# DVE work on per-edge data in the fast path: PSUM ledger reads and first-layer dot products

A Trainium2 kernel in raw Bass, reviewed for correctness before it was run.

## The reference

~~~python
import numpy as np
import jax
import jax.numpy as jnp
def _softmax(x, axis=-1):
    return jax.nn.softmax(x, axis=axis)
def _gelu(x):
    return jax.nn.gelu(x, approximate=True)
def _silu(x):
    return jax.nn.silu(x)
def _sigmoid(x):
    return jax.nn.sigmoid(x)
def _layernorm(x, axis=-1, eps=1e-05):
    m = jnp.mean(x, axis=axis, keepdims=True)
    v = jnp.var(x, axis=axis, keepdims=True)
    return (x - m) / jnp.sqrt(v + eps)
def _scatter_add(tgt, idx, src, axis=0):
    return tgt.at[idx].add(src)
def _segment_sum(src, seg, n):
    return jax.ops.segment_sum(src, seg, n)
kernel_name = 'mk_adj_preln_d2_adj_r2_2c888b'
def setup_inputs(seed: int=0):
    np.random.seed(seed)
    _w = jnp.asarray
    def _rec_inputs():
        import jax
        import jax.numpy as jnp
        _gk = jax.random.key(seed)
        x = -0.001003 + 1 * jax.random.normal(jax.random.fold_in(_gk, 1), (6144, 128), jnp.float32)
        _a = jax.random.bernoulli(jax.random.fold_in(_gk, 2), 0.000325521, (6144, 6144))
        adj = _a.astype(jnp.int32)
        return (x, adj)
    x, adj = _rec_inputs()
    def _L0_gnn_setup():
        import jax, jax.numpy as jnp
        import numpy as np
        M = 6144
        N = 6144
        D = 128
        TEMPERATURE = 0.07
        NEG_PAD = jnp.float32(-2 ** 32 + 1)
        key = jax.random.key(seed)
        k1, k2, k3, k4 = jax.random.split(key, 4)
        xx_anchor = jax.random.normal(k1, (M, D), dtype=jnp.float32)
        inp = jax.random.normal(k2, (N, D), dtype=jnp.float32)
        adj = (jax.random.uniform(k3, (M, N)) < 0.002).astype(jnp.int32)
        limit = jnp.sqrt(6.0 / (D + D)).astype(jnp.float32)
        weight = jax.random.uniform(k4, (D, D), minval=-limit, maxval=limit, dtype=jnp.float32)
        return {'xx_anchor': xx_anchor, 'input': inp, 'adj': adj, 'weight': weight}
    _L0_gnn_all = _L0_gnn_setup()
    _L0_gnn_in = {k: v for k, v in _L0_gnn_all.items() if k in ('input', 'weight')}
    del _L0_gnn_all
    def _L1_gnn_setup():
        import jax, jax.numpy as jnp
        import numpy as np
        N = 4096
        IN = 128
        OUT = 128
        THR = 0.0001
        ALPHA = 0.2
        NEG = -1000000000.0
        key = jax.random.key(seed)
        k1, k2, k3, k4 = jax.random.split(key, 4)
        inp = jax.random.normal(k1, (N, IN), jnp.float32)
        W = jax.random.normal(k2, (IN, OUT), jnp.float32) * (1.414 * np.sqrt(2.0 / (IN + OUT)))
        a = jax.random.normal(k3, (2 * OUT, 1), jnp.float32) * (1.414 * np.sqrt(2.0 / (2 * OUT + 1)))
        adj = jax.random.randint(k4, (N, N), 0, 2, jnp.int32)
        return {'input': inp, 'W': W, 'a': a, 'adj': adj, 'M': N}
    _L1_gnn_all = _L1_gnn_setup()
    _L1_gnn_in = {k: v for k, v in _L1_gnn_all.items() if k in ('W', 'a')}
    del _L1_gnn_all
    return {'x': x, 'adj': adj, 'L0_gnn_input': _L0_gnn_in['input'], 'L0_gnn_weight': _L0_gnn_in['weight'], 'L1_gnn_W': _L1_gnn_in['W'], 'L1_gnn_a': _L1_gnn_in['a']}
def reference(x, adj, L0_gnn_input, L0_gnn_weight, L1_gnn_W, L1_gnn_a):
    import jax
    import jax.numpy as jnp
    def _L0_gnn_ref(xx_anchor, input, adj, weight):
        import jax, jax.numpy as jnp
        import numpy as np
        M = 6144
        N = 6144
        D = 128
        TEMPERATURE = 0.07
        NEG_PAD = jnp.float32(-2 ** 32 + 1)
        anchor_adj = jnp.einsum('md,de,ne->mn', xx_anchor, weight, input)
        scores = jnp.where(adj > 0, anchor_adj, NEG_PAD)
        atten = jax.nn.softmax(scores / TEMPERATURE, axis=1)
        return atten @ input
    def _L1_gnn_ref(input, W, a, adj, M):
        import jax, jax.numpy as jnp
        import numpy as np
        N = 4096
        IN = 128
        OUT = 128
        THR = 0.0001
        ALPHA = 0.2
        NEG = -1000000000.0
        h = input @ W
        a_src = a[:OUT, 0]
        a_dst = a[OUT:, 0]
        e = jax.nn.leaky_relu((h[:M] @ a_src)[:, None] + (h @ a_dst)[None, :], negative_slope=ALPHA)
        valid = (adj[:M] > 0) & (h.sum(axis=1) != 0)[None, :]
        att = jax.nn.softmax(jnp.where(valid, e, NEG), axis=1)
        att = jnp.where(valid, att, 0.0)
        L = valid.sum(axis=1).astype(h.dtype)
        top = att.max(axis=1)
        attention = jnp.where(att >= THR, att, 0.0) * L[:, None]
        attention = jnp.where((top > THR)[:, None], attention, 0.0)
        h_prime = attention @ h
        return jax.nn.elu(h[:M] + h_prime)
    h = jnp.maximum(_layernorm(x, axis=-1), 0.0)
    x = x + _L0_gnn_ref(h, L0_gnn_input, adj, L0_gnn_weight)
    h = jnp.maximum(_layernorm(x, axis=-1), 0.0)
    x = x + _L1_gnn_ref(h, L1_gnn_W, L1_gnn_a, adj, 6144)
    return x
_drawn_inputs = setup_inputs
def setup_inputs(seed=0):
    import zlib
    import numpy as np
    out = dict(_drawn_inputs(seed))
    spreads = {}
    factors = {}
    for name, (base, spread) in spreads.items():
        noise = np.random.default_rng([zlib.crc32(name.encode()), seed]).standard_normal(out[name].shape)
        drawn = base * np.exp(spread * noise) if base else spread * noise
        out[name] = jnp.asarray(drawn.astype(out[name].dtype))
    for name, factor in factors.items():
        out[name] = (out[name] * factor).astype(out[name].dtype)
    return out
~~~

## The kernel before

This version passed the check below.

Parts that the change does not touch are left out, as marked.

~~~python
import concourse.bass as bass
from concourse import mybir
import itertools
from contextlib import ExitStack
F32 = mybir.dt.float32
BF16 = mybir.dt.bfloat16
I32 = mybir.dt.int32
U32 = mybir.dt.uint32
U8 = mybir.dt.uint8
F8 = mybir.dt.float8e4
ALU = mybir.AluOpType
ACT = mybir.ActivationFunctionType
AX = mybir.AxisListType.X
P = 128
EPS = 1e-5
TEMPERATURE = 0.07
NEG_PAD = float(-2 ** 32 + 1)
NEG = -1000000000.0
THR = 0.0001
ALPHA = 0.2
RSQRT_SEED = float(0x5F3759DF)
LIMIT = 0
# ... lines 23 to 44 left out
def dense_path(nc, x, adj, inp, w0, w1, a, out):
    N, D = x.shape
    T = N // P
    C = 512
    NC = N // C
    Q = C // P
# ... lines 51 to 54 left out
    with ExitStack() as ctx:
        def sb(name, shape, dt=F32):
            return ctx.enter_context(nc.sbuf_tensor("d_" + name, shape, dt))
        def sem(name):
            return ctx.enter_context(nc.semaphore("d_" + name))
# ... lines 60 to 94 left out
        def pb(name):
            return ctx.enter_context(nc.psum_tensor("d_" + name, [P, C], F32))
# ... lines 97 to 159 left out
        def attention(layer):
# ... lines 161 to 170 left out
            with nc.Block() as block:
# ... lines 172 to 187 left out
                def _(dve):
                    link = Chain(dve, chain)
                    with dve.Fori(0, T) as t:
# ... lines 191 to 196 left out
                        else:
                            link(nc.vector.scalar_tensor_tensor(mask[:], adj_sb[:], 0.0, col_valid[:],
                                                                ALU.is_gt, ALU.mult, accum_out=n_valid[:]))
                        dve.sem_inc(adj_used, 1)
                        dve.wait_ge(filled, t + 1)
# ... lines 202 to 219 left out
                        else:
                            link(last)
                        link(nc.vector.reduce_max(row_max[:], scores[:], AX))
                        nc.vector.tensor_scalar(scores[:], scores[:], row_max[:], None,
                                                ALU.subtract).then_inc(centred, 1)
# ... lines 225 to 227 left out
                        if layer:
                            link(nc.vector.tensor_scalar(scores[:], scores[:], recip[:], None, ALU.mult))
                            link(nc.vector.tensor_tensor(scores[:], scores[:], mask[:], ALU.mult))
                            link(nc.vector.reduce_max(top[:], scores[:], AX))
                            link(nc.vector.scalar_tensor_tensor(factor[:], top[:], THR, n_valid[:], ALU.is_gt, ALU.mult))
                            link(nc.vector.scalar_tensor_tensor(scores[:], scores[:], THR, scores[:],
# ... lines 234 to 249 left out
                def _(act):
                    with act.Fori(0, T) as t:
# ... lines 252 to 257 left out
                        nc.scalar.activation(scores[:], scores[:], ACT.Exp, bias=zero_c[:],
                                             scale=1.0 if layer else 1.0 / TEMPERATURE,
                                             accum_out=row_sum[:]).then_inc(exp_r, 1)
                        for c in range(NC):
                            act.wait_ge(turned, t * NC + (c + 1))
# ... lines 263 to 358 left out
def fast_path(nc, x, adj, inp, w0, w1, a, out, overflow):
    N, D = x.shape
    T = N // P
    B = 4
    SIZES = [B] * (T // B)
    PART = 16
    NB = len(SIZES)
    FROM = [sum(SIZES[:b]) for b in range(NB)]
    FOLD = 512
    BLOCKS = N // FOLD
    G = 3
    THIRD = N // G
    TB = THIRD // FOLD
    RING = 4
    QUARTERS = 4
    NKEY = QUARTERS * 8
    LEVELS = 3
    SLOTS = 16
    BG = B * G
    LW = 2 * SLOTS + 1
    LP = LW + 1
    FEW = 4
    REC = D + 3
    BIAS_E = 127
    FAR = 1e30
    KEY_BITS = 9
    SMALL = 448
    PIECES = 3
    RW = PIECES * SLOTS
    GAP = 512.0
    Q = 8
    NQ = T // Q
    QG = Q * G
    PK = 3 * PIECES + 1
    inp_v = inp.rearrange("(p t) d -> p t d", p=P)
    a_v = a.rearrange("(k d) o -> d (k o)", k=2)
    tables = [nc.dram_tensor(f"table{g}", [THIRD, REC], F32, kind="Internal").ap() for g in range(G)]
    def rows_of(tensor, b, start=0):
        t0, size = FROM[b] - start, SIZES[b]
        return tensor[t0 * P:(t0 + size) * P, :].rearrange("(p j) d -> p j d", j=size)
    def table_of(b):
        g = FROM[b] * P // THIRD
        return rows_of(tables[g], b, g * THIRD // P)
    def last_of(g):
        return max(b for b in range(NB) if FROM[b] * P < (g + 1) * THIRD)
    ctx = ExitStack()
    with ctx:
        def sb(name, shape, dt=F32):
            return ctx.enter_context(nc.sbuf_tensor(name, shape, dt))
        def sem(name):
            return ctx.enter_context(nc.semaphore(name))
        def bank(name):
            return ctx.enter_context(nc.psum_tensor(name, [P, 512], F32))
        x_all = sb("x_all", [P, T, D])
        E0 = sb("E0", [P, T, REC])
        arena = sb("arena", [P, 2 * T * REC])
        inp_sb = E0[:].rearrange("p t c -> p (t c)")[:, 0:T * D].rearrange("p (t d) -> p t d", d=D)
        ring = arena[:, 0:RING * THIRD].bitcast(I32).rearrange("p (r c) -> p r c", r=RING)
        sign = arena[:, RING * THIRD:RING * THIRD * 3 // 2].bitcast(BF16).rearrange("p (r c) -> p r c", r=RING)
        E = [E0[:]] + [arena[:, i * T * REC:(i + 1) * T * REC].rearrange("p (t c) -> p t c", c=REC) for i in range(2)]
        X_late = arena[:, T * REC:T * REC + BG * D].rearrange("p (e d) -> p e d", d=D)
        R_all = sb("R_all", [P, T * G, P], F8)
        RT_all = sb("RT_all", [P, T * G, P], F8)
        ohs_all = sb("ohs_all", [P, T * G, SLOTS], BF16)
        idx_all = sb("idx_all", [P, T * G], U32)
        idx_near = sb("idx_near", [P, T, G], U32)
        src_all = sb("src_all", [P, T])
        pen_all = sb("pen_all", [P, T, SLOTS], BF16)
        empty_all = sb("empty_all", [P, T])
        keys = sb("keys", [P, 2, B, QUARTERS, 8], I32)
        cand = sb("cand", [P, B, LEVELS, NKEY])
        lists = sb("lists", [P, B, SLOTS])
        lists3 = sb("lists3", [P, 2, B, G, LP], BF16)
        code_f = sb("code_f", [P, B * NKEY])
        col_i = sb("col_i", [P, B * NKEY], I32)
        col_f = sb("col_f", [P, B * NKEY])
        exp_i = sb("exp_i", [P, B * NKEY], I32)
        top_i = sb("top_i", [P, B * NKEY], I32)
        above = sb("above", [P, G, B, SLOTS])
        cum = sb("cum", [P, G + 1, B])
        deg = sb("deg", [P, B, G], BF16)
        over_rest = sb("over_rest", [P, B * NKEY])
        over_key = sb("over_key", [P, B * QUARTERS])
        over_list = sb("over_list", [P, B])
        over_end = sb("over_end", [P, BG])
        over = sb("over", [P, 4])
        over1 = sb("over1", [P, 1])
        below = sb("below", [P, BG, P], BF16)
        led = sb("led", [P, BG, LW])
        pick = sb("pick", [P, BG, 2, SLOTS])
        idx_f = sb("idx_f", [P, BG])
        spare_row = sb("spare_row", [P, B, G])
        no_edge = sb("no_edge", [P, BG])
        X = sb("X", [P, 2, BG, D])
        mean_w = sb("mean_w", [P, B, D])
        g_r = sb("g_r", [P, B, D])
        g3 = sb("g3", [P, PIECES, B, D], BF16)
        hx = sb("hx", [P, B, D])
        hx_t = sb("hx_t", [P, B, P])
        hid = sb("hid", [P, B, D])
        hid_t = sb("hid_t", [P, B, P])
        RTp = sb("RTp", [P, BG, P])
        s_e = sb("s_e", [P, 2, BG])
        s_w = sb("s_w", [P, BG])
        s3 = sb("s3", [P, BG, PIECES], BF16)
        pick3 = sb("pick3", [P, BG, PIECES, SLOTS], BF16)
        sc = sb("sc", [P, B, SLOTS])
        ex = sb("ex", [P, B, SLOTS])
        mi = sb("mi", [P, B, 2])
        mi_w = sb("mi_w", [P, B, 2])
        mi3 = sb("mi3", [P, B, PIECES, 2], BF16)
        mie = sb("mie", [P, BG, 2])
        d_e = sb("d_e", [P, BG])
        x_e = sb("x_e", [P, BG])
        p_e = sb("p_e", [P, BG])
        stats = sb("stats", [P, PART, 6])
        mv = sb("mv", [P, B, 2])
        var = sb("var", [P, B])
        rstd = sb("rstd", [P, B])
        shift = sb("shift", [P, B])
        half_var = sb("half_var", [P, B])
        newton = sb("newton", [P, B])
        mv_x = sb("mv_x", [P, PART, 2])
        var_x = sb("var_x", [P, PART])
        half_x = sb("half_x", [P, PART])
        newton_x = sb("newton_x", [P, PART])
        rstd_x = sb("rstd_x", [P, T])
        shift_x = sb("shift_x", [P, T])
        hs = sb("hs", [P, 2, B, REC])
        hs_b = hs[:].rearrange("p q b c -> p (q b c)").bitcast(BF16).rearrange("p (q b c) -> p q b c", q=2, b=B)
        cap = sb("cap", [P, B])
        dst_w = sb("dst_w", [P, B])
        ident = sb("ident", [P, P])
        step_of = sb("step_of", [P, P], BF16)
        ones = sb("ones", [P, P])
        inp_sum = sb("inp_sum", [P, D])
        tri_lt = sb("tri_lt", [P, P], BF16)
        tri_le = sb("tri_le", [P, P], BF16)
        bits = sb("bits", [P, BLOCKS, P], BF16)
        key_one = sb("key_one", [P, P], BF16)
        key_add = sb("key_add", [P, FOLD], BF16)
        iota_b = sb("iota_b", [P, P], BF16)
        slot_of = sb("slot_of", [P, BG, SLOTS], BF16)
        half_c = sb("half_c", [P, 1])
        zero_c = sb("zero_c", [P, 1])
# ... lines 504 to 508 left out
        K = [bank("K0"), bank("K1")]
        SA, SB = bank("SA"), bank("SB")
        G0, G1 = bank("G0"), bank("G1")
        W0, W1 = bank("W0"), bank("W1")
        def spread_bank(t):
            return [G0, G1, W0, G0][t]
        def one_hot_bank(k):
# ... lines 516 to 524 left out
        signed, folded, keys_used = sem("signed"), sem("folded"), sem("keys_used")
        deg_r, pref_r, R_r, lists_r, lists_kept = sem("deg_r"), sem("pref_r"), sem("R_r"), sem("lists_r"), sem("lists_kept")
        idx_r = sem("idx_r")
        X_r = [sem(f"X_r{b}") for b in range(NB)]
# ... lines 529 to 543 left out
        def tiles(b):
            return bass.ds(FROM[b], SIZES[b])
        def edges(b):
            return bass.ds(FROM[b] * G, SIZES[b] * G)
        def wait(eng, s, value):
            if value > 0:
                eng.wait_ge(s, value)
        def x_of(b):
            return X_late if b == NB - 1 else X[:, b % 2]
        def att_of(b):
            return {NB - 2: K[1], NB - 1: K[0]}.get(b, W1)
        def small_of(b):
            return SA[:, SMALL:SMALL + 3 * SIZES[b]]
        def cols(bank_, b):
            return bank_[:, 0:SIZES[b] * D].rearrange("p (b m) -> p b m", m=D)
# ... lines 559 to 571 left out
        sm = code_f[:, 112:112 + B]
        sc2, vm2, ex2 = (cand_w[:, i * Q * SLOTS:(i + 1) * Q * SLOTS].rearrange("p (t s) -> p t s", s=SLOTS)
                         for i in range(3))
        pk, pk_w = (above_w[:, i * Q * 3:(i + 1) * Q * 3].rearrange("p (t k) -> p t k", k=3) for i in range(2))
# ... lines 576 to 580 left out
        RPARTS = [sum((SIZES[k] * G + 3) // 4 for k in range(b)) for b in range(NB + 1)]
        def parts_of(b):
            return RPARTS[b + 1] - RPARTS[b]
        S2 = [W0, W1]
        S3 = [SA, SB]
        att2 = [K[0], K[1], G0, G1]
        def halves(j):
# ... lines 588 to 594 left out
        with nc.Block() as block:
# ... lines 596 to 641 left out
            def _(pool):
# ... lines 643 to 678 left out
                pool.iota(spare_row[:], pattern=[[1, B], [THIRD, G]], base=1, channel_multiplier=15,
                          allow_small_or_imprecise_dtypes=True)
                pool.iota(slot_of[:], pattern=[[0, BG], [-1, SLOTS]], base=0, channel_multiplier=1,
                          allow_small_or_imprecise_dtypes=True).then_inc(pool_const, 1)
                pool.wait_ge(pool_const, 1)
                link.reset()
                def neighbours(b, first, last):
# ... lines 686 to 688 left out
                    for e in range(first, last):
                        at = FROM[b] * G + e
                        pool.indirect_dma_start(
                            out=x_of(b)[:, e, :], out_offset=None, in_=inp,
                            in_offset=bass.IndirectOffsetOnAxis(ap=idx_all[:, at:at + 1], axis=0)
                        ).then_inc(X_r[b], 16)
                def scale_mean(b):
# ... lines 696 to 698 left out
                    size = SIZES[b]
                    link(pool.tensor_tensor(mean_w[:, 0:size], mean_b[:].unsqueeze(1).broadcast_to([P, size, D]),
                                            empty_all[:, tiles(b)].unsqueeze(2).broadcast_to([P, size, D]), ALU.mult))
                def add_mean(b):
                    pool.wait_ge(hx_r, b + 1)
# ... lines 704 to 720 left out
                EARLY = 8
# ... lines 722 to 874 left out
            def _(dve):
# ... lines 876 to 880 left out
                dve.wait_ge(init_r, 1)
                tt, ts, stt = nc.vector.tensor_tensor, nc.vector.tensor_scalar, nc.vector.scalar_tensor_tensor
                copy = nc.vector.tensor_copy
                link = Chain(dve, chain)
# ... lines 885 to 891 left out
                def decode(b):
                    q, size = b % 2, SIZES[b]
                    w = size * NKEY
                    dve.wait_ge(keys_used, FROM[b] + size)
                    kk = keys[:, q, 0:size].rearrange("p b q e -> p (b q e)")
                    copy(code_f[:, 0:w], kk)
                    worst = over_key[:, 0:size * QUARTERS].rearrange("p (b q) -> p b q", q=QUARTERS)
                    tt(worst, worst, keys[:, q, 0:size, :, 7], ALU.max)
                    link(ts(col_i[:, 0:w], kk, FOLD - 1, None, ALU.bitwise_and))
                    link(ts(col_f[:, 0:w], col_i[:, 0:w], float(1 - (BIAS_E + KEY_BITS) * FOLD), None, ALU.add))
                    for level in range(LEVELS):
                        ts(exp_i[:, 0:w], code_f[:, 0:w].bitcast(I32), 23, None, ALU.logical_shift_right)
                        link(ts(top_i[:, 0:w], code_f[:, 0:w].bitcast(I32), 0x7F800000, None, ALU.bitwise_and))
                        stt(cand[:, 0:size, level, :], exp_i[:, 0:w].rearrange("p (b e) -> p b e", b=size), float(FOLD),
                            col_f[:, 0:w].rearrange("p (b e) -> p b e", b=size), ALU.mult, ALU.add)
                        link(tt(code_f[:, 0:w], code_f[:, 0:w], top_i[:, 0:w].bitcast(F32), ALU.subtract))
                    tt(over_rest[:, 0:w], over_rest[:, 0:w], code_f[:, 0:w], ALU.max)
                def list_columns(b):
                    q, size = b % 2, SIZES[b]
                    for t in range(size):
                        last = nc.vector.max(lists[:, t, 0:8], cand[:, t].rearrange("p l e -> p (l e)"))
                    link(last)
                    for t in range(size):
                        last = nc.vector.match_replace(cand[:, t].rearrange("p l e -> p (l e)"), lists[:, t, 0:8],
                                                       cand[:, t].rearrange("p l e -> p (l e)"), -FAR)
                    link(last)
                    for t in range(size):
                        last = nc.vector.max(lists[:, t, 8:16], cand[:, t].rearrange("p l e -> p (l e)"))
                    link(last)
                    for g in range(G):
                        last = ts(above[:, g, 0:size], lists[:, 0:size], float(g * THIRD), None, ALU.is_gt)
                    link(last)
                    link(nc.vector.reduce_sum(cum[:, 0:G, 0:size], above[:, :, 0:size], AX))
                    tt(deg[:, 0:size].rearrange("p b g -> p g b"), cum[:, 0:G, 0:size], cum[:, 1:G + 1, 0:size], ALU.subtract
                       ).then_inc(deg_r, 1)
                def spread_lists(b):
                    q, size = b % 2, SIZES[b]
                    ts(pen_all[:, tiles(b), :], above[:, 0, 0:size], -1.0, FAR, ALU.add, ALU.mult)
                    tt(over_list[:, 0:size], over_list[:, 0:size], lists[:, 0:size, SLOTS - 1], ALU.max)
                    ts(empty_all[:, tiles(b)], cum[:, 0, 0:size], 0.0, None, ALU.is_equal).then_inc(empty_r, 1)
                    per_third = lists[:, 0:size].unsqueeze(2).broadcast_to([P, size, G, SLOTS])
                    link(copy(lists3[:, q, 0:size, :, 0:SLOTS], per_third))
                    link(tt(lists3[:, q, 0:size, :, SLOTS:2 * SLOTS], per_third, lists3[:, q, 0:size, :, 0:SLOTS],
                            ALU.subtract))
                def ends_of_rows(b):
                    q, size = b % 2, SIZES[b]
                    n_e = size * G
                    dve.wait_ge(pref_r, b + 1)
                    tt(below[:, 0:n_e], iota_b[:].unsqueeze(1).broadcast_to([P, n_e, P]),
                       SA[:, BG:BG + n_e].unsqueeze(2).broadcast_to([P, n_e, P]), ALU.is_lt).then_inc(below_r, 1)
                    tt(lists3[:, q, 0:size, :, 2 * SLOTS].rearrange("p b g -> p g b"),
                       SA[:, 0:n_e].rearrange("p (b g) -> p g b", g=G), cum[:, 1:G + 1, 0:size], ALU.subtract)
                    tt(over_end[:, 0:n_e], over_end[:, 0:n_e], SA[:, BG:BG + n_e], ALU.max).then_inc(lists3_r, 1)
                def columns_of_edges(b):
                    size = SIZES[b]
                    n_e = size * G
                    dve.wait_ge(lists_r, b + 1)
                    copy(led[:, 0:n_e], SA[:, 0:n_e * LW].rearrange("p (e c) -> p e c", c=LW)).then_inc(lists_kept, 1)
                    dve.wait_ge(lists_kept, b + 1)
                    link(tt(ohs_all[:, edges(b), :], slot_of[:, 0:n_e],
                            led[:, 0:n_e, 2 * SLOTS:2 * SLOTS + 1].broadcast_to([P, n_e, SLOTS]), ALU.is_equal))
                    link(tt(pick[:, 0:n_e], ohs_all[:, edges(b), :].unsqueeze(2).broadcast_to([P, n_e, 2, SLOTS]),
                            led[:, 0:n_e, 0:2 * SLOTS].rearrange("p e (c s) -> p e c s", c=2), ALU.mult))
                    link(nc.vector.reduce_sum(idx_f[:, 0:n_e], pick[:, 0:n_e].rearrange("p e c s -> p e (c s)"), AX))
                    link(stt(no_edge[:, 0:n_e], idx_f[:, 0:n_e], 0.0,
                             spare_row[:, 0:size].rearrange("p b g -> p (b g)"), ALU.is_equal, ALU.mult))
                    link(tt(idx_f[:, 0:n_e], idx_f[:, 0:n_e], no_edge[:, 0:n_e], ALU.add))
                    ts(idx_all[:, edges(b)], idx_f[:, 0:n_e], -1.0, None, ALU.add)
                    for g in range(G):
                        last = ts(idx_near[:, tiles(b), g], idx_f[:, 0:n_e].rearrange("p (b g) -> p b g", g=G)[:, :, g],
                                  float(g * THIRD + 1), float(-g * THIRD - 1), ALU.max, ALU.add)
                    last.then_inc(idx_r, 1)
                def record(b):
                    q, size = b % 2, SIZES[b]
                    dve.wait_ge(h_r, b + 1)
                    part = small_of(b).rearrange("p (b c) -> p b c", c=3)
                    copy(src_all[:, tiles(b)], part[:, :, 0])
                    link(ts(cap[:, 0:size], part[:, :, 2], 0.0, 2 * FAR, ALU.not_equal, ALU.mult))
                    dve.wait_ge(h_kept, b + 1)
                    dst = hs[:, q, 0:size, D + 2]
                    pieces = hs_b[:, q, 0:size]
                    link(stt(dst, cap[:, 0:size], -FAR, part[:, :, 1], ALU.add, ALU.min))
                    link(copy(pieces[:, :, 2 * D], dst))
                    link(tt(dst_w[:, 0:size], dst, pieces[:, :, 2 * D], ALU.subtract))
                    link(copy(pieces[:, :, 2 * D + 1], dst_w[:, 0:size]))
                    tt(pieces[:, :, 2 * D + 2], dst_w[:, 0:size], pieces[:, :, 2 * D + 1], ALU.subtract).then_inc(rec_r, 1)
                def score(b):
                    n_e = SIZES[b] * G
                    dve.wait_ge(X_r[b], n_e * 16)
                    for t in range(SIZES[b]):
                        dve.wait_ge(spread_r, FROM[b] + t + 1)
                        prod = spread_bank(t)[:, 0:G * P].rearrange("p (g d) -> p g d", g=G)
                        link(tt(prod, prod, x_of(b)[:, t * G:(t + 1) * G, :], ALU.mult))
                        last = nc.vector.reduce_sum(s_e[:, b % 2, t * G:(t + 1) * G], prod, AX)
                        last.then_inc(spread_used, 1)
                def pieces_of_scores(b):
                    n_e = SIZES[b] * G
                    s, parts = s_e[:, b % 2, 0:n_e], s3[:, 0:n_e]
                    dve.wait_ge(spread_used, FROM[b] + SIZES[b])
                    link(copy(parts[:, :, 0], s))
                    link(tt(s_w[:, 0:n_e], s, parts[:, :, 0], ALU.subtract))
                    link(copy(parts[:, :, 1], s_w[:, 0:n_e]))
                    link(tt(parts[:, :, 2], s_w[:, 0:n_e], parts[:, :, 1], ALU.subtract))
                    tt(pick3[:, 0:n_e], ohs_all[:, edges(b), :].unsqueeze(2).broadcast_to([P, n_e, PIECES, SLOTS]),
                       parts.unsqueeze(3).broadcast_to([P, n_e, PIECES, SLOTS]), ALU.mult).then_inc(so_r, 1)
                def split_g(b):
                    size = SIZES[b]
                    dve.wait_ge(g_high, b + 1)
                    link(tt(g_r[:, 0:size], cols(W0, b), g3[:, 0, 0:size], ALU.subtract))
                    link(copy(g3[:, 1, 0:size], g_r[:, 0:size]))
                    tt(g3[:, 2, 0:size], g_r[:, 0:size], g3[:, 1, 0:size], ALU.subtract).then_inc(g3_r, 1)
                def centre(b):
                    size = SIZES[b]
                    score_, top = sc[:, 0:size], mi[:, 0:size, 0]
                    dve.wait_ge(rows_r, b + 1)
                    link(nc.vector.reduce_sum(score_, SB[:, 0:size * RW].rearrange("p (b c s) -> p b s c", b=size, c=PIECES), AX))
                    link(tt(score_, score_, pen_all[:, tiles(b), :], ALU.add))
                    link(nc.vector.reduce_max(top, score_, AX))
                    tt(score_, score_, mi[:, 0:size, 0:1].broadcast_to([P, size, SLOTS]), ALU.subtract).then_inc(centred, 1)
                def normalise(b):
                    size = SIZES[b]
                    parts = mi3[:, 0:size]
                    dve.wait_ge(ex_r, b + 1)
                    link(nc.vector.reduce_sum(sm[:, 0:size], ex[:, 0:size], AX))
                    link(nc.vector.reciprocal(mi[:, 0:size, 1], sm[:, 0:size]))
                    link(copy(parts[:, :, 0, :], mi[:, 0:size]))
                    link(tt(mi_w[:, 0:size], mi[:, 0:size], parts[:, :, 0, :], ALU.subtract))
                    link(copy(parts[:, :, 1, :], mi_w[:, 0:size]))
                    tt(parts[:, :, 2, :], mi_w[:, 0:size], parts[:, :, 1, :], ALU.subtract).then_inc(p_r, 1)
                def differences(b):
                    n_e = SIZES[b] * G
                    dve.wait_ge(pe_r, b + 1)
                    link(nc.vector.reduce_sum(
                        mie[:, 0:n_e], SB[:, B * RW:B * RW + n_e * 2 * PIECES].rearrange("p (e c k) -> p e k c", c=PIECES, k=2),
                        AX))
                    tt(d_e[:, 0:n_e], s_e[:, b % 2, 0:n_e], mie[:, 0:n_e, 0], ALU.subtract).then_inc(d_r, 1)
                def shares(b):
                    n_e = SIZES[b] * G
                    dve.wait_ge(exp_e_r, b + 1)
                    link(tt(p_e[:, 0:n_e], x_e[:, 0:n_e], mie[:, 0:n_e, 1], ALU.mult))
                    wait(dve, att_r, b)
                    tt(RTp[:, 0:n_e], RT_all[:, edges(b), :], p_e[:, 0:n_e].unsqueeze(2).broadcast_to([P, n_e, P]), ALU.mult
                       ).then_inc(RTp_r, 1)
                def rsqrt_of(rstd_, var_, half_, newton_):
                    link(ts(rstd_.bitcast(I32), var_.bitcast(I32), -0.5, RSQRT_SEED, ALU.mult, ALU.add))
                    for _ in range(3):
                        link(tt(newton_, rstd_, rstd_, ALU.mult))
                        link(tt(newton_, newton_, half_, ALU.mult))
                        link(stt(rstd_, newton_, 1.5, rstd_, ALU.add, ALU.mult))
                def norms_of_x(k):
                    part = bass.ds(k * PART, PART)
# ... lines 1043 to 1050 left out
                    rsqrt_of(rstd_x[:, part], var_x[:], half_x[:], newton_x[:])
                    stt(shift_x[:, part], mv_x[:, :, 0], -1.0, rstd_x[:, part], ALU.mult, ALU.mult).then_inc(ln_x_r, 1)
                def add_attention(b):
                    dve.wait_ge(mean_added, b + 1)
# ... lines 1055 to 1062 left out
                def norms(b):
# ... lines 1064 to 1066 left out
                    rsqrt_of(rstd[:], var[:], half_var[:], newton[:])
                    stt(shift[:], mv[:, :, 0], -1.0, rstd[:], ALU.mult, ALU.mult).then_inc(ln_r, 1)
                for n in range(NB + 5):
                    b1, b2, b3, b4 = n - 1, n - 2, n - 3, n - 4
# ... lines 1071 to 1112 left out
                    if n == 0:
                        dve.wait_ge(inp_loaded, 16)
                        nc.vector.reduce_sum(inp_sum[:], inp_sb.rearrange("p t d -> p d t"), AX).then_inc(inp_summed, 1)
                    if 0 <= b2 < NB:
                        differences(b2)
                    link.step()
                    link.reset()
                nc.vector.reduce_max(over[:, 0:1], over_rest[:], AX)
                nc.vector.reduce_max(over[:, 1:2], over_key[:], AX)
                nc.vector.reduce_max(over[:, 2:3], over_list[:], AX)
                link(nc.vector.reduce_max(over[:, 3:4], over_end[:], AX))
                ts(over[:, 0:1], over[:, 0:1], float(FOLD), None, ALU.is_ge)
                ts(over[:, 1:2], over[:, 1:2], float(FOLD), None, ALU.is_ge)
                ts(over[:, 2:3], over[:, 2:3], 0.0, None, ALU.is_gt)
                link(ts(over[:, 3:4], over[:, 3:4], float(P), None, ALU.is_gt))
                nc.vector.reduce_sum(over1[:], over[:], AX).then_inc(over_r, 1)
                dve.wait_ge(over_sum, 1)
                copy(overflow[0:1, 0:1], SB[0:1, 511:512])
                def take(i):
                    for g in range(G):
                        dve.wait_ge(E_r[g][i], Q * 16)
                        pieces = E[g][:, rows8(i), D:D + 2].bitcast(BF16)[:, :, 0:PIECES]
                        last = tt(sel[i % 2][:, :, g], ohs_all[:, edges8(i), :].rearrange("p (t g) s -> p t g s", g=G)[:, :, g, :]
                                  .unsqueeze(2).broadcast_to([P, Q, PIECES, SLOTS]),
                                  pieces.unsqueeze(3).broadcast_to([P, Q, PIECES, SLOTS]), ALU.mult)
                    last.then_inc(take_r, 1)
                    dve.wait_ge(take_r, i + 1)
                def centre2(i):
                    dve.wait_ge(rows2_r, i + 1)
                    link(nc.vector.reduce_sum(sc2, S2[i % 2][:, 0:Q * RW].rearrange("p (t c s) -> p t s c", t=Q, c=PIECES), AX))
                    link(tt(sc2, sc2, src_all[:, rows8(i)].unsqueeze(2).broadcast_to([P, Q, SLOTS]), ALU.add))
                    link(stt(sc2, sc2, ALPHA, sc2, ALU.mult, ALU.max))
                    link(tt(sc2, sc2, pen_all[:, rows8(i), :], ALU.add))
                    copy(pk[:, :, 0], src_all[:, rows8(i)])
                    ts(vm2, sc2, -0.1 * FAR, None, ALU.is_gt)
                    link(nc.vector.reduce_max(pk[:, :, 1], sc2, AX))
                    tt(sc2, sc2, pk[:, :, 1:2].broadcast_to([P, Q, SLOTS]), ALU.subtract).then_inc(cen2, 1)
                    nc.vector.reduce_sum(nval, vm2, AX)
                def norm2(i):
                    dve.wait_ge(ex2_r, i + 1)
                    link(nc.vector.reduce_sum(sm2, ex2, AX))
                    link(nc.vector.reciprocal(pk[:, :, 2], sm2))
                    pieces = pk3[:, :, 0:3 * PIECES].rearrange("p t (c k) -> p t c k", k=3)
                    stt(pk3[:, :, PK - 1], pk[:, :, 2], THR, nval, ALU.is_gt, ALU.mult)
                    link(copy(pieces[:, :, 0, :], pk))
                    link(tt(pk_w, pk, pieces[:, :, 0, :], ALU.subtract))
# ... lines 1159 to 1162 left out
                def differences2(i):
                    dve.wait_ge(shares2_r, i + 1)
                    link(nc.vector.reduce_sum(
                        m3, spread_shares(i)[:, :, 0:3 * PIECES].rearrange("p e (c k) -> p e k c", k=3), AX))
                    m = m3.rearrange("p (t g) k -> p t g k", g=G)
                    for g in range(G):
                        last = tt(u_e[:, :, g], E[g][:, rows8(i), D + 2], m[:, :, g, 0], ALU.add)
                    link(last)
                    link(stt(u_e, u_e, ALPHA, u_e, ALU.mult, ALU.max))
                    link(tt(u_e, u_e, m[:, :, :, 1], ALU.subtract))
                    ts(u_e, u_e, 0.0, None, ALU.min).then_inc(d2_r, 1)
                def weights2(i):
                    dve.wait_ge(exp2_e_r, i + 1)
                    link(tt(w_e, x2_e, m3[:, :, 2], ALU.mult))
                    link(stt(w_e, w_e, THR, w_e, ALU.is_ge, ALU.mult))
                    link(tt(w_e, w_e, spread_shares(i)[:, :, PK - 1], ALU.mult))
                def shares2(j):
                    wait(dve, att2_r, j - 1)
                    e = bass.ds(j * BG, BG)
                    w = w_e[:, (j % 2) * BG:(j % 2 + 1) * BG]
                    tt(RTp2[j % 2], RT_all[:, e, :], w.unsqueeze(2).broadcast_to([P, BG, P]), ALU.mult).then_inc(RTp2_r, 1)
                def add_own(j):
                    dve.wait_ge(att2_r, j + 1)
                    dve.wait_ge(h2_r[j % 2], 16 * sum(len(halves(k)) for k in range(j % 2, j + 1, 2)))
                    tt(z[j % 2], quads(att2[j % 4]), h2[j % 2], ALU.add).then_inc(z_r, 1)
                def result(j):
                    dve.wait_ge(z_r, j + 1)
                    link(stt(x_all[:, rows4(j), :], z[j % 2], 0.0, x_all[:, rows4(j), :], ALU.max, ALU.add))
                    dve.wait_ge(e_r, j + 1)
                    stt(x_all[:, rows4(j), :], zr[j % 2], -1.0, x_all[:, rows4(j), :], ALU.add, ALU.add).then_inc(out_r, 1)
                for i in range(NQ + 2):
                    e1, e2 = 0 <= i - 1 < NQ, 0 <= i - 2
# ... lines 1195 to 1217 left out
            def _(pe):
# ... lines 1219 to 1233 left out
                def spread(b, t):
# ... lines 1235 to 1238 left out
                    for g in range(G):
                        for c in range(PIECES):
                            last = mm(spread_bank(t)[:, g * P:(g + 1) * P], R_all[:, (FROM[b] + t) * G + g, :],
                                      g3[:, c, t, :], start=(c == 0), stop=(c == PIECES - 1))
                    last.then_inc(spread_r, 1)
                def first_edges(b):
                    pe.wait_ge(deg_r, b + 1)
                    wait(pe, lists_kept, b)
                    wait(pe, rec_r, b - 2)
                    n_e = SIZES[b] * G
                    rhs = deg[:, 0:SIZES[b]].rearrange("p b g -> p (b g)")
                    mm(SA[:, 0:n_e], tri_lt[:], rhs, start=True, stop=True)
                    mm(SA[:, BG:BG + n_e], tri_le[:], rhs, start=True, stop=True).then_inc(pref_r, 1)
                def make_R(b):
                    pe.wait_ge(below_r, b + 1)
# ... lines 1254 to 1272 left out
                def edges_lists(b):
                    pe.wait_ge(R_r, RPARTS[b + 1])
                    pe.wait_ge(lists3_r, b + 1)
                    for t in range(SIZES[b]):
                        for g in range(G):
                            e = t * G + g
                            last = mm(SA[:, e * LW:(e + 1) * LW], R_all[:, FROM[b] * G + e, :],
                                      lists3[:, b % 2, t, g, 0:LW], start=True, stop=True)
                    last.then_inc(lists_r, 1)
                def rows(b):
# ... lines 1283 to 1299 left out
                def attend(b):
# ... lines 1301 to 1303 left out
                    for t in range(SIZES[b]):
                        for g in range(G):
                            e = t * G + g
                            last = mm(att_of(b)[:, t * D:(t + 1) * D], RTp[:, e, :], x_of(b)[:, e, :],
                                      start=(g == 0), stop=(g == G - 1))
                    last.then_inc(att_r, 1)
# ... lines 1310 to 1327 left out
                def project_hid(b):
                    pe.wait_ge(hid_kept, b + 1)
                    pe.wait_ge(lists_kept, min(b + 3, NB))
                    wait(pe, rec_r, b)
                    for t in range(SIZES[b]):
# ... lines 1333 to 1421 left out
def build(nc, *args):
    with nc.sbuf_tensor("overflow", [P, 1], I32) as overflow:
# ... lines 1424 to 1428 left out
INPUTS = ["x", "adj", "L0_gnn_input", "L0_gnn_weight", "L1_gnn_W", "L1_gnn_a"]
def kernel(**inputs):
# ... lines 1431 to 1435 left out
    for name in INPUTS:
        array = np.ascontiguousarray(inputs[name])
        arrays["in_" + name] = array
        args.append(nc.dram_tensor("in_" + name, array.shape, mybir.dt.from_np(array.dtype), kind="ExternalInput").ap())
    out = nc.dram_tensor("out_x", arrays["in_x"].shape, F32, kind="ExternalOutput").ap()
# ... lines 1441 to 1444 left out
~~~

## The change

The change shortens VectorE work in the fast path. `columns_of_edges` drops the `led` staging copy and reads the gathered lists straight from PSUM bank `SA`, releasing the bank through `lists_kept` once the products in `pick` are made. `score` replaces a multiply followed by a row reduction with one `scalar_tensor_tensor` per edge, whose `accum_out` writes the dot product into `s_e`. The `led` buffer is freed.

~~~diff
--- before.py
+++ after.py
@@ -443,9 +443,8 @@
         over_end = sb("over_end", [P, BG])
         over = sb("over", [P, 4])
         over1 = sb("over1", [P, 1])
         below = sb("below", [P, BG, P], BF16)
-        led = sb("led", [P, BG, LW])
         pick = sb("pick", [P, BG, 2, SLOTS])
         idx_f = sb("idx_f", [P, BG])
         spare_row = sb("spare_row", [P, B, G])
         no_edge = sb("no_edge", [P, BG])
@@ -945,14 +944,14 @@
                 def columns_of_edges(b):
                     size = SIZES[b]
                     n_e = size * G
                     dve.wait_ge(lists_r, b + 1)
-                    copy(led[:, 0:n_e], SA[:, 0:n_e * LW].rearrange("p (e c) -> p e c", c=LW)).then_inc(lists_kept, 1)
+                    led = SA[:, 0:n_e * LW].rearrange("p (e c) -> p e c", c=LW)
+                    link(tt(ohs_all[:, edges(b), :], slot_of[:, 0:n_e],
+                            led[:, :, 2 * SLOTS:2 * SLOTS + 1].broadcast_to([P, n_e, SLOTS]), ALU.is_equal))
+                    tt(pick[:, 0:n_e], ohs_all[:, edges(b), :].unsqueeze(2).broadcast_to([P, n_e, 2, SLOTS]),
+                       led[:, :, 0:2 * SLOTS].rearrange("p e (c s) -> p e c s", c=2), ALU.mult).then_inc(lists_kept, 1)
                     dve.wait_ge(lists_kept, b + 1)
-                    link(tt(ohs_all[:, edges(b), :], slot_of[:, 0:n_e],
-                            led[:, 0:n_e, 2 * SLOTS:2 * SLOTS + 1].broadcast_to([P, n_e, SLOTS]), ALU.is_equal))
-                    link(tt(pick[:, 0:n_e], ohs_all[:, edges(b), :].unsqueeze(2).broadcast_to([P, n_e, 2, SLOTS]),
-                            led[:, 0:n_e, 0:2 * SLOTS].rearrange("p e (c s) -> p e c s", c=2), ALU.mult))
                     link(nc.vector.reduce_sum(idx_f[:, 0:n_e], pick[:, 0:n_e].rearrange("p e c s -> p e (c s)"), AX))
                     link(stt(no_edge[:, 0:n_e], idx_f[:, 0:n_e], 0.0,
                              spare_row[:, 0:size].rearrange("p b g -> p (b g)"), ALU.is_equal, ALU.mult))
                     link(tt(idx_f[:, 0:n_e], idx_f[:, 0:n_e], no_edge[:, 0:n_e], ALU.add))
@@ -979,11 +978,13 @@
                     n_e = SIZES[b] * G
                     dve.wait_ge(X_r[b], n_e * 16)
                     for t in range(SIZES[b]):
                         dve.wait_ge(spread_r, FROM[b] + t + 1)
-                        prod = spread_bank(t)[:, 0:G * P].rearrange("p (g d) -> p g d", g=G)
-                        link(tt(prod, prod, x_of(b)[:, t * G:(t + 1) * G, :], ALU.mult))
-                        last = nc.vector.reduce_sum(s_e[:, b % 2, t * G:(t + 1) * G], prod, AX)
+                        for e in range(t * G, (t + 1) * G):
+                            g = e - t * G
+                            prod = spread_bank(t)[:, g * P:(g + 1) * P]
+                            last = stt(prod, prod, 1.0, x_of(b)[:, e, :], ALU.mult, ALU.mult,
+                                       accum_out=s_e[:, b % 2, e:e + 1])
                         last.then_inc(spread_used, 1)
                 def pieces_of_scores(b):
                     n_e = SIZES[b] * G
                     s, parts = s_e[:, b % 2, 0:n_e], s3[:, 0:n_e]
~~~

## The check

The check is the build for the chip, then a run in the instruction-level simulator with its race detector on. The run must end, and the outputs must be finite and agree with the reference within bounds. The ways it can end:

A. it passes
B. a data race: two accesses to the same memory (SBUF, PSUM or DRAM) that nothing orders, a PSUM bank conflict among them
C. a semaphore race: a wait that different increments can meet, or an increment or clear that is not ordered with a wait and can change what the wait sees
D. deadlock or hang: instructions wait on each other for ever, whether the build finds the cycle, the simulator stops, or the run times out
E. NaN or inf turns up in an output or on the way
F. wrong values: finite, but they differ from the reference by more than the check allows
G. a read of memory that was never written or still holds another tile's data, or an access out of bounds
H. the build refuses the kernel: no space, an operand or instruction that the hardware rules do not allow, or a check of the builder such as low-precision accumulation
I. the chip stops the program with an error

## The review, before the run

**Bank `SA` in `columns_of_edges`.** PE writes `SA[:, 0:396]` (n_e = 12, LW = 33) in `edges_lists`, and DVE waits for `lists_r`. Two `tt` instructions now read the bank where one copy did. `lists_kept` sits on the second, so it fires only after both reads, since the first is closed by `link`. PE's next writes there are held by `wait(pe, lists_kept, b)` in `first_edges` and by `pe.wait_ge(lists_kept, min(b + 3, NB))` in `project_hid`. The longer hold on the bank stays inside the same window.

**Counts.** `lists_kept` still rises once per batch, on DVE only, so `dve.wait_ge(lists_kept, b + 1)` has one way to be met. Only a DVE `link` was added before the release, so no new cross-engine edge can close a cycle.

**`ohs_all` and `pick`.** The `ohs_all` write is linked before the `pick` multiply reads it. The `pick` write is covered by the `lists_kept` wait before `reduce_sum`. `lists_kept` used to fire before `ohs_all` was written, so no existing reader could have relied on it for that tensor.

**Operand rules.** Each `tt` has one SBUF input and one PSUM input, within the Trainium skill's PSUM limit of one PSUM tensor input per VectorE instruction. The broadcast column and the `p e c s` view keep their old shapes, with at most three free dimensions. All operands start at partition 0.

**`score`, ordering.** Each tile issues three `stt` instructions, and only the last increments `spread_used`. The earlier two are covered because DVE is a strict FIFO. The passing kernel already relies on this: `list_columns` links only the last of several `max` calls. The unmarked `lists3` write in `ends_of_rows` is likewise released to PE by the `lists3_r` on the following `tt`.

`pieces_of_scores` waits for `FROM[b] + SIZES[b]`, four increments per batch, as before. `G0` serves t = 0 and t = 3. Its release for t = 0 comes from the g = 2 instruction, behind g = 0 and g = 1. The dropped `link` ordered product before reduction, and that dependency is now inside one instruction.

**`score`, shapes and coverage.** `prod` is `[P, 128]`, `x_of(b)[:, e, :]` is `[P, 128]`, and `s_e[:, b % 2, e:e + 1]` is `[P, 1]` F32. Over t = 0..3 and g = 0..2, all 12 columns are written. `prod` is PSUM F32, read and written in place at identical addresses, as the old multiply did. `X_r[b]` still gates the gathered rows at 12 × 16.

**Meaning of `accum_out`.** This place deserves the least trust. The result must be a sum that overwrites its target, although the second operation is `ALU.mult`. `dense_path` uses the same form: `ALU.is_gt, ALU.mult, accum_out=n_valid[:]` yields a count of valid columns, which requires a sum. Both paths are built, so the builder already accepts the form. If the fast path alone runs in the check, the earlier pass did not exercise its values.

**Numerics.** The factor 1.0 is exact and the accumulator is fp32. Only summation order can differ over 128 terms, around 1e-5 on scores of tens. Division by 0.07 keeps that near 1e-4 in the exponent. `d_e` and the three bf16 pieces come from the same `s_e`, so they stay consistent.

**Removal of `led`.** Dropping it saves 1584 bytes per partition and no visible line still uses the outer name. An alias in an omitted scratch definition would stop the build. Nothing shown suggests one.

**Incidental waits.** `columns_of_edges` and `pieces_of_scores` still contain links or self-waits. Apart from the product before the reduction in `score` and `pick` before `reduce_sum`, no visible same-engine read depended on the links that were removed.

Chances: A 0.90, B 0.03, C 0.01, D 0.01, E 0.01, F 0.02, G 0.005, H 0.01, I 0.005.

Forecast: A.

## The result

The version passed the check. It also gave the right result on a Trainium2 chip.

## Which parts matter

Each of these was run through the same check:

- the change without its part at lines 447 to 447 (from `led = sb("led", [P, BG, LW])`) of the kernel before: passed the check
- the change without its part at lines 983 to 985 (from `prod = spread_bank(t)[:, 0:G * P].rearrange("p (g d) -> p g d", g=G)`) of the kernel before: passed the check

## Why

**Bank `SA` in `columns_of_edges`.** With 12 edges and `LW` = 33, the ledger fills columns 0 to 395 of the 512 in the bank. PE writes it in `edges_lists`, and DVE starts after `dve.wait_ge(lists_r, b + 1)`. Two DVE instructions now read it. `lists_kept` is raised by the second, after the first is closed by `link`, so a raised `lists_kept` means both reads are done.

PE's next writes to that region stand behind `wait(pe, lists_kept, b)` in `first_edges`. `project_hid` has its own wait, `pe.wait_ge(lists_kept, min(b + 3, NB))`. Each batch still raises the semaphore once, so none of these values had to change.

Had the increment been put on the `ohs_all` comparison, `dve.wait_ge(lists_kept, b + 1)` would no longer have covered the `pick` product. That would be a race on `pick`, between the product and the `reduce_sum` that reads it (not run).

**Reads after writes on DVE.** The Trainium skill, in "VectorE: DVE Perf Modes", says that a DVE instruction may read stale data from the one just before it when no semaphore stands between them. In `columns_of_edges` the change keeps a fence at each such place that it touches:
- `link(tt(ohs_all...` stands before the product that reads `ohs_all`.
- `dve.wait_ge(lists_kept, b + 1)` stands before the `reduce_sum` over `pick`.

Dropping that wait would have left `pick` unordered, and moving it above the product would have made DVE wait for its own later increment and hang (neither was run).

**`score`.** The old pair was a product and a reduction with a `link` between. One `stt` now does both, so that dependence lies inside one instruction. Each tile issues three of them. Only the last carries `last.then_inc(spread_used, 1)`, which keeps four increments a batch and fits `dve.wait_ge(spread_used, FROM[b] + SIZES[b])`.

An increment on each of the three would give twelve a batch. The wait in `pieces_of_scores` could then pass before all scores were written (not run).

The first two of the three carry no mark of their own. They rest on DVE working in order. `list_columns` relies on the same thing when it links only the last of its `max` calls.

**Columns and operands.** `accum_out=s_e[:, b % 2, e:e + 1]` uses `e` from `t * G` to `(t + 1) * G - 1`, so t = 0 to 3 fill columns 0 to 11. Using `g` as the column would have filled only three and left nine unwritten or stale (not run). Each changed instruction takes one PSUM and one SBUF tensor, and `prod` stays F32, so neither PSUM operand rule is broken.

**Meaning of `accum_out`.** It must sum the products and overwrite its target. `dense_path` already used `ALU.mult, accum_out=n_valid[:]` for a count.

**What the runs decide.** The whole change passes. With the `score` part taken out it still passes, so the direct reads of `SA` hold without it. With the `led` allocation kept it also passes, so freeing that space is not what the result rests on.

**What they leave open.** No run isolates `score` with the old `led` copy. The lines that choose between the two paths are left out. The adjacency averages 6144 × 0.000325521, about 2 edges a row, far under the 16 slots, which makes the fast path likely but does not prove it. Whether the change saves time was not run.

## On a chip

The version gave the right result on a Trainium2 chip, so other timings and inputs remain open, and which of the two paths ran there is not shown. The PSUM page of the Trainium skill says that two engines on one bank and quadrant at once raise an error or return wrong data; here `lists_r`, `lists_kept`, `spread_r` and `spread_used` are among the semaphores that keep PE and DVE apart (PE's own wait on `spread_used` is not in the printed lines), and how many chip runs were made is not shown.

## The review in hindsight

The forecast was right. The step that decided it was following `lists_kept` to the second `tt`, noting that the first is closed by `link`, and matching the one increment a batch to the waits in `first_edges` and `project_hid`. Counting `spread_used` as four a batch and `s_e` as 12 columns closed the other half.

One step was firmer than its support. "Both paths are built, so the builder already accepts the form" is not shown by a printed line, since most of `build` is left out, though the `overflow` flag that `fast_path` writes at run time points that way; the `accum_out` line in `dense_path` is only a sign that the form is accepted.

"The earlier two are covered because DVE is a strict FIFO" is sound: the increment on the third fires when that instruction completes, and DVE works in order, so the earlier writes have finished. The precedent quoted next to it supports it too: `list_columns` links only its last `max`, and that version passed.

## What to carry to other kernels

When a staging copy out of PSUM is removed, find every instruction that now reads the bank and check that the release sits on the last of them. When one instruction is split into several or two are merged, recount the increments per trip against every wait. Check too that each DVE result still has a wait or an explicit drain between its writer and the next DVE reader, because program order on that engine does not make the data visible.
